# A change to a kernel

A Trainium2 kernel in raw Bass. Each change is traced through the code before it is run; then its result is given, and at the end why.

## The inputs

From the reference program:

~~~python
kernel_name = 'mk_adaln_ffn_d1_seqx_r4_66b874'
~~~

The reference program's inputs, by name, type and shape:

~~~text
x: float32 [4, 512, 512]
cond_2048: float32 [4, 512]
L0_cond_W_emb: float32 [512, 1024]
L0_cond_b_emb: float32 [1024]
L0_cond_g_norm: float32 [512]
L0_cond_W_qkv: float32 [512, 1536]
L0_cond_g_q: float32 [32]
L0_cond_g_k: float32 [32]
L0_cond_W_out: float32 [512, 512]
L0_ffn_ln1_w: float32 [512]
L0_ffn_ln2_w: float32 [512]
L0_ffn_kv_d_w: float32 [512, 128]
L0_ffn_q_d_w: float32 [512, 128]
L0_ffn_k_u_w: float32 [128, 256]
L0_ffn_v_u_w: float32 [128, 512]
L0_ffn_q_u_w: float32 [128, 256]
L0_ffn_rope_k_w: float32 [512, 256]
L0_ffn_rope_q_w: float32 [128, 256]
L0_ffn_o_w: float32 [512, 512]
L0_ffn_sh_gate: float32 [512, 256]
L0_ffn_sh_up: float32 [512, 256]
L0_ffn_sh_down: float32 [256, 512]
L0_ffn_r_gate: float32 [7, 512, 256]
L0_ffn_r_up: float32 [7, 512, 256]
L0_ffn_r_down: float32 [7, 256, 512]
L0_ffn_router_w: float32 [512, 7]
L0_ffn_router_b: float32 [7]
~~~

## The kernel

This version passes the check below. Parts that the changes do not touch are left out, as marked.

~~~python
from contextlib import ExitStack
import math
import numpy as np
import concourse.bass as bass
from concourse import mybir
F32 = mybir.dt.float32
F32R = mybir.dt.float32r
I32 = mybir.dt.int32
ALU = mybir.AluOpType
ACT = mybir.ActivationFunctionType
AX = mybir.AxisListType
P = 128
B, S, D = 4, 512, 512
NT, NC = S // P, D // P
H, DH = 16, 32
# ... lines 16 to 33 left out
NB = 2 * B
STEPS_H = H * NT
NSTEPS = NB * STEPS_H
# ... lines 37 to 45 left out
def before_heads(j):
    keys = [key for part in normalize(j) for key in part] + [("x", j, c) for c in range(NC)]
    square, norm, scale = normalize(j + 1)
    for n in range(2 * NT):
        keys += [("qk", j, n)] + ([("hsum", j, n - 1)] if n else [])
        keys += {2: square, 5: norm, 6: scale}.get(n, [])
    keys += [("hsum", j, 2 * NT - 1)] + [("hnorm", j, n) for n in range(4)] + [("hscale", j, 0, c) for c in "kq"]
    keys += [("v", j, t) for t in range(NT - 1)] + [("turn", j, 0, c) for c in "qk"] + [("v", j, NT - 1)]
    return keys + [("hscale", j, 1, c) for c in "kq"] + [("turn", j, 1, c) for c in "qk"]
def by_turns(k, p):
    return k == NB - 1 and p >= NPR - 2
def beside_heads(k):
    i, j, after, at = k - 1, k + 1, k + 2, {}
    def put(steps, keys):
        for m, key in zip(steps, keys):
            at.setdefault(m, []).append(key)
    each = lambda kind, b, n: [(kind, b, x) for x in range(n)]
    turns = lambda b, g: [("turn", b, g, c) for c in "kq"]
    hscales = lambda b, g: [("hscale", b, g, c) for c in "kq"]
    for b in (i, k):
        past = STEPS_H * (k - b)
        for p in range(NPR if b >= 0 else 0):
            if not by_turns(b, p):
                keys = [(11, ("sums", b, p))]
                if p % 2:
                    c = p // 2
                    last = b == NB - 1 and by_turns(b, p + 2)
                    keys += [(14, ("inverse", b, c)), (17, ("inverse_out", b, c)), (19, ("inverse_in", b, c)),
                             (22 if last else 24, ("divide", b, c)),
                             (23 if last else 25 if c else 31, ("o_split", b, c))]
                for m, key in keys:
                    if 0 <= STEPS_P * p + m - past < STEPS_H:
                        put((STEPS_P * p + m - past,), [key])
    if i >= 0:
        put((23, 27, 31, 35) if phase(j) == 1 else (25, 29, 33, 37), each("out", i, NT))
        if phase(i) == 2:
            put((28, 33, 36, 41), each("square2", i, NT))
            put((43, 43, 44, 44), each("norm2", i, 4))
            put((47, 47, 49, 49), each("scale2", i, NT))
            put((51, 52, 54, 55), each("x2", i, NC))
            put((59, 62), each("router", i, 2))
    if k == 0:
        put((12, 13, 15, 16), each("x", j, NC))
        for g, m in ((2, 1), (3, 9)):
            put((m, m + 1), hscales(0, g))
            put((m + 3, m + 5), turns(0, g))
    if j < NB and phase(j) == 1:
        for n, m in enumerate((17, 18, 20, 21, 23, 24, 26, 27) if k == 0 else (3, 5, 7, 11, 13, 15, 19, 21)):
            put((m, m + 2), [("qk", j, n), ("hsum", j, n)])
        put((30, 31, 32, 33) if k == 0 else (24, 25, 26, 27), each("hnorm", j, 4))
        put((26, 30, 33, 39) if k == B - 2 else (39, 47, 55, 59), each("v", j, NT))
        for g in range(NG):
            late = 3 if k == 0 and g == 0 else 0
            put((28, 29) if g == 0 and k else (33, 34) if g == 0 else (30 + 8 * g, 31 + 8 * g), hscales(j, g))
            put((32 + 8 * g + late, 34 + 8 * g + late), turns(j, g))
    elif j < NB:
        put((2, 5), [("kv_d", j), ("q_d", j)])
        for n in range(2 * NT):
            put((9 + 2 * n, 10 + 2 * n), [("qk", j, n), ("rope", j, n)])
        put((27, 31, 35, 39), each("v", j, NT))
        for g in range(NG):
            put((32 + 8 * g, 34 + 8 * g), turns(j, g))
    if after < NB:
        square, norm, scale = normalize(after)
        if phase(j) == 1:
            put((40, 41, 42, 43) if k == 0 else (24, 25, 28, 29), square)
            put((44, 45, 46, 47), norm)
            put((51, 52, 53, 54), scale)
        else:
            put((14, 16, 20, 22), square)
            put((26, 27, 28, 30), norm)
            put((31, 35, 36, 39), scale)
        put((60, 61, 62, 63), each("x", after, NC))
    if k == NB - 1:
        put((63,), [("back", k, NPR - 2)])
    if k == 0:
        put(range(40, 40 + NC), [("wo1", n) for n in range(NC)])
    if k == B - 2:
        put(range(57, 64), [("w2", n) for n in range(7)])
    if k == B:
        put(range(59, 63), [("wo2", n) for n in range(4)])
    if k == NB - 1:
        put((16,), [("upto", k)])
        put(range(50, 50 + NC + NI), [("ws", n) for n in range(NC + NI)])
    return at
# ... lines 131 to 136 stand in the diff
    k, m = divmod(M, STEPS_H)
    p, n = divmod(m, STEPS_P)
    return k, p, n % 2, n // 2
def head_of(p, side):
    return p // 2 * HPG + p % 2 + 2 * side
def slot_of(p, side):
    return p % 4 * 2 + side
def max_turn(M):
    p, m = divmod(M + TURN_AHEAD, STEPS_P)
    return p if m == 0 and 0 < p < NB * NPR else None
def loads_at(m):
    if m % STEPS_P:
        return ()
    q = m // STEPS_P + 3
    return (q // NPR, q % NPR),
def pair_done(M):
    m = M - (STEPS_P - 1) - LAG - 1
    return m // STEPS_P if m >= 0 and m % STEPS_P == 0 else None
IN_ORDER = list(FIRST) + [("max", 0)]
for M_ in range(NSTEPS):
    IN_ORDER += [("max", max_turn(M_))] if max_turn(M_) else []
    IN_ORDER += BESIDE[M_ // STEPS_H].get(M_ % STEPS_H, [])
IN_ORDER += AFTER
# ... lines 160 to 166 stand in the diff
NSHARED = B * NT
NROUTED = (2 * B * S - NR) // P + NR
NTILES = NSHARED + NROUTED
ROUTED = range(NSHARED, NTILES)
SPARE = P
def to_second(r):
    return r % 2 and r < NROUTED - 1
EXPERT_ORDER = (1, 3, 2, 4, 5, 6, 0)
BY_DVE = ((0, 0), (0, 1), (0, 2))
BY_POOL = [(e, c) for e in EXPERT_ORDER for c in range(3) if (e, c) not in BY_DVE]
PAY = 3
SMALL_AT, TILES_AT, TILES_SIZE = 1152, 8160, 24576
WEIGHTS_AT, SBUF_END = TILES_AT + TILES_SIZE, 229344
class Ring:
    def __init__(self, name, sem, banks, no=None):
        self.banks, self.n, self.no = banks, len(banks), no
        self.full = [sem(f"{name}_full{i}") for i in range(self.n)]
        self.free = [sem(f"{name}_free{i}") for i in range(self.n)]
    def item(self, m):
        return self.no[m] if self.no else m
    def bank(self, m):
        return self.banks[self.item(m) % self.n]
    def wait_free(self, eng, m):
        m = self.item(m)
        if m >= self.n:
            eng.wait_ge(self.free[m % self.n], m // self.n)
    def wait_full(self, eng, m):
        m = self.item(m)
        eng.wait_ge(self.full[m % self.n], m // self.n + 1)
    def wait_read(self, eng, m):
        m = self.item(m)
        eng.wait_ge(self.free[m % self.n], m // self.n + 1)
    def filled(self, ins, m):
        ins.then_inc(self.full[self.item(m) % self.n], 1)
    def cleared(self, ins, m):
        ins.then_inc(self.free[self.item(m) % self.n], 1)
def build(nc, x_d, cond_d, wemb_d, bemb_d, gnorm_d, wqkv_d, gq_d, gk_d, wout_d, ln1_d, ln2_d, kvd_d,
          qd_d, ku_d, vu_d, qu_d, rk_d, rq_d, ow_d, gate_d, up_d, down_d, rw_d, rb_d, cos_d, sin_d,
          out_d):
    dram = lambda name, shape: nc.dram_tensor(name, shape, F32, kind="Internal").ap()
    x1_s = dram("x1_s", (B, P, NT, D))
    acc_s = dram("acc_s", (B * S + SPARE, D))
    acc2_s = dram("acc2_s", (B * S + SPARE, D))
    x2_s = dram("x2_s", (B * S + SPARE, D))
    by_batch = lambda t: t[0:B * S].rearrange("(b t p) n -> b p t n", t=NT, p=P)
    split_s = dram("split_s", (NG, P, 4, S))
    inv_s = dram("inverse_s", (HPG, S))
    with ExitStack() as ctx:
        sem = lambda name: ctx.enter_context(nc.semaphore(name))
        psum = ctx.enter_context(nc.psum_tensor("psum", [P, 8, 512], F32))
        at = lambda name, where, shape, dt=F32: nc.alloc_sbuf_tensor_at(name, shape, dt, offset=where)
        class Strip:
            def __init__(self, where):
                self.where = where
            def __call__(self, name, shape, dt=F32):
                t = at(name, self.where, shape, dt)
                self.where += -(-math.prod(shape[1:]) * 4 // 32) * 32
                return t
        small = Strip(SMALL_AT)
        ident, identr = small("ident", [P, P]), small("identr", [P, P], F32R)
        below = small("below", [P, P])
        causal = small("causal", [P, S])
        vcol = small("vcol", [P, 38])
        logits = small("logits", [P, B * NT, NE])
        mask = small("mask", [P, P], F32R)
        modall = small("modall", [P, B, 2 * NC])
# ... lines 233 to 242 left out
        assert small.where <= TILES_AT
# ... lines 244 to 246 left out
        assert heads_.where == TILES_AT + TILES_SIZE
# ... lines 248 to 253 left out
        assert tiles.where == TILES_AT + TILES_SIZE
        first = Strip(WEIGHTS_AT)
        w1h, w1l = first("w1_hi", [P, NC, 3 * D], F32R), first("w1_lo", [P, NC, 3 * D], F32R)
        w1_raw = at("w1_raw", first.where - 4 * NC * 3 * D, [P, NC, 3 * D])
        o1h, o1l = first("wout_hi", [P, NC, D], F32R), first("wout_lo", [P, NC, D], F32R)
        o1_raw = at("wout_raw", first.where - 4 * NC * D, [P, NC, D])
        second = Strip(WEIGHTS_AT)
        w2h, w2l = second("w2_hi", [P, 3328], F32R), second("w2_lo", [P, 3328], F32R)
        w2_raw = at("w2_raw", second.where - 4 * 3328, [P, 3328])
# ... lines 263 to 265 left out
        o2_raw = at("wo_raw", second.where - 4 * NC * D, [P, NC, D])
        res = second("res", [P, NT, D])
        ln2row = second("ln2_row", [P, D])
        assert second.where <= first.where
# ... lines 270 to 277 left out
        oc = at("o_by_tokens", rest.where - 4 * S, [P, NT, P])
# ... lines 279 to 287 left out
        wemb = at("w_emb", rest.where - 4 * (2 * NT * RD + NT * 2 * H + S + 2 * NC * S), [P, NC, 2 * D])
        last_ = Strip(WEIGHTS_AT)
        esh, esl = last_("shared_hi", [P, NC + NI, 512], F32R), last_("shared_lo", [P, NC + NI, 512], F32R)
        es_raw = at("shared_raw", WEIGHTS_AT + 4 * (NC + NI) * 512, [P, NC + NI, 512])
# ... lines 292 to 294 left out
        ew_raw = [at(f"expert{e}_raw", er_lo_at + e * ew_size, [P, NC + NI, 512]) for e in range(NR)]
        assert rest.where <= last_.where <= SBUF_END
        work = Strip(last_.where - ew_size * 2 * NR)
        onehot = at("row_onehot", work.where, [P, 2, NT, P], F32R)
        passed = at("tile_ends_passed", work.where, [P, NROUTED, NR - 1])
# ... lines 300 to 316 left out
        assert work.where <= last_.where - ew_size * (2 * NR - 1)
# ... lines 318 to 393 left out
        def _(sp):
            def split_no(j, g):
                return NG * j + g + 1
            def store_k(j, g):
                ring.wait_read(sp, ("turn", j, g, "k"))
# ... lines 399 to 402 left out
            def store_q(j, g):
                if j < B:
                    sp.wait_ge(v_lo, VALUE_NO["turn", j, g, "q"] + 1)
                else:
                    ring.wait_read(sp, ("turn", j, g, "q"))
# ... lines 408 to 452 left out
                    ring.wait_full(sp, ("x", j - 1, NC - 1))
                if j < B:
                    src = x_d[j].rearrange("(t p) n -> p t n", p=P)
                else:
                    src = x1_s[j - B]
                    sp.wait_ge(y1_st, 16 * (j - B + 1))
                sp.dma_start(xt[:, :, :], src).then_inc(x_ld, 16)
            def store_x1(i):
                for t in (NT - 2, NT - 1):
                    ring.wait_read(sp, ("out", i, t))
                sp.dma_start(x1_s[i], yt[:, :, :]).then_inc(y1_st, 16)
            def load_residuals(i):
                if i > B:
                    ring.wait_full(sp, ("x2", i - 1, NC - 1))
                    sp.wait_ge(x2_st, 16 * (i - B))
                    sp.wait_ge(acc_st, 16 * (i - B))
                else:
                    sp.wait_ge(y1_st, 16 * B)
                sp.dma_start(yt[:, :, :], x_d[i - B].rearrange("(t p) n -> p t n", p=P)).then_inc(r_ld, 16)
                sp.dma_start(res[:, :, :], x1_s[i - B]).then_inc(r_ld, 16)
            def store_acc(i):
                sp.wait_ge(acc_ok, NT * (i - B + 1))
                sp.dma_start(by_batch(acc_s)[i - B], yt[:, :, :]).then_inc(acc_st, 16)
            def store_x2(i):
                sp.wait_ge(h_n, NT * (i - B + 1))
                sp.dma_start(by_batch(x2_s)[i - B], res[:, :, :]).then_inc(x2_st, 16)
            sp.dma_start(vrow[0:16, :], cond_d.rearrange("b (c p) -> (b c) p", p=P)).then_inc(v_ld, 16)
            for row, rows, src in ((16, 8, bemb_d), (24, 4, gnorm_d), (28, 4, ln1_d)):
                sp.dma_start(vrow[row:row + rows, :], src.rearrange("(c p) -> c p", p=P)).then_inc(v_ld, 16)
            for row, src in ((32, gq_d), (33, gk_d)):
                sp.dma_start(vrow[row:row + 1, :].rearrange("a (h d) -> a h d", d=DH),
                             src.rearrange("(a d) -> a d", a=1).unsqueeze(1).broadcast_to([1, HPG, DH])).then_inc(v_ld, 16)
            load_x(0)
            for n in range(2):
                sp.dma_start(wemb[:, 2 * n:2 * n + 2, :],
                             wemb_d.rearrange("(k p) n -> p k n", p=P)[:, 2 * n:2 * n + 2]).then_inc(wemb_ld, 16)
            for c in range(NC):
                sp.dma_start(w1_raw[:, c, :], wqkv_d[c * P:(c + 1) * P, :]).then_inc(w1_ld[c // 2], 16)
            sp.dma_start(rope[:, 0], cos_d.rearrange("(t p) r -> p t r", p=P)).then_inc(v2_ld, 16)
            sp.dma_start(rope[:, 1], sin_d.rearrange("(t p) r -> p t r", p=P)).then_inc(v2_ld, 16)
            sp.dma_start(rwt[:, :, 0:NR], rw_d.rearrange("(c p) e -> p c e", p=P)).then_inc(v2_ld, 16)
            sp.dma_start(rb[:, 0:NR], rb_d.rearrange("(a e) -> a e", a=1).broadcast_to([P, NR])).then_inc(v2_ld, 16)
            sp.dma_start(o1_raw[:, :, :], wout_d.rearrange("(c p) n -> p c n", p=P)).then_inc(o1_ld, 16)
            sp.wait_ge(c_ok, CONSTANTS)
            for t_ in (acc_s, acc2_s, x2_s):
                sp.dma_start(t_[B * S:, :], oh[:, 0, :].bitcast(F32)).then_inc(spare_set, 16)
            load_x(1)
            store_k(0, 0)
            place_first("k")
            store_q(0, 0)
            place_first("q")
            load_pair(0, 1)
            store_k(0, 1)
            store_q(0, 1)
            for q in (2, 3):
                load_pair(0, q)
            w2_parts = [(0, 128, kvd_d), (128, 128, qd_d), (256, 256, rk_d), (W2_KU, 256, ku_d), (W2_Q, 256, qu_d),
                        (W2_Q + 256, 256, rq_d), (W2_VU, 512, vu_d)]
            for k in range(NB):
                i, j = k - 1, k + 1
                for m in range(STEPS_H):
                    if max_turn(k * STEPS_H + m) is not None:
                        place_rows(max_turn(k * STEPS_H + m))
                    for key in BESIDE[k].get(m, ()):
                        if key[0] == "sums":
                            take_sums(*key[1:])
                        elif key[0] == "inverse_out":
# ... lines 520 to 526 stand in the diff
                        if k + next_ < NB and (k or m):
                            load_pair(k + next_, q)
                    if i >= B and m == 14:
                        load_residuals(i)
                    if m == (22 if k == 0 else 6) and k + 2 < NB:
                        load_x(k + 2)
                    if i >= 0 and phase(i) == 1 and m == (38 if k == B - 2 else 46):
                        store_x1(i)
                    if i >= 0 and phase(i) == 2 and m == 46:
                        store_acc(i)
                    if i >= 0 and phase(i) == 2 and m == 54:
                        store_x2(i)
                    if k == B - 2 and m in W2_LOADS:
                        if m == min(W2_LOADS):
                            ring.wait_full(sp, ("v", B - 1, NT - 1))
                        for n in W2_LOADS[m]:
                            to, width, src = w2_parts[n]
                            if to < W2_KU:
                                out = w2_raw[:, 0:W2_KU].rearrange("p (c n) -> p c n", c=NC)[:, :, to:to + width]
                                sp.dma_start(out, src.rearrange("(c p) n -> p c n", p=P)).then_inc(w2_ld, 16)
                            else:
                                sp.dma_start(w2_raw[:, to:to + width], src).then_inc(w2_ld, 16)
                    if k == B and m == 54:
                        ring.wait_full(sp, ("out", B - 1, NT - 1))
                        sp.dma_start(o2_raw[:, :, :], ow_d.rearrange("(c p) n -> p c n", p=P)).then_inc(o2_ld, 16)
                        sp.dma_start(ln2row[:, :], ln2_d.rearrange("(a n) -> a n", a=1).broadcast_to([P, D])).then_inc(o2_ld, 16)
                    if k == NB - 1 and m == 38:
                        ring.wait_full(sp, ("v", LAST, NT - 1))
                        for to, src in ((0, gate_d), (INNER, up_d)):
                            sp.dma_start(es_raw[:, 0:NC, to:to + INNER],
                                         src[0].rearrange("(c p) i -> p c i", p=P)).then_inc(es_ld, 16)
                        sp.dma_start(es_raw[:, NC:, :], down_d[0].rearrange("(c p) i -> p c i", p=P)).then_inc(es_ld, 16)
            load_residuals(LAST)
            def load_rows(i):
                if i >= 2:
                    sp.wait_ge(t_mm, i - 1)
                sp.dma_start(xg[:, i % 2, :], x2_s[i * P:(i + 1) * P, :]).then_inc(xg_ld[i % 2], 16)
            def store(i):
                sp.wait_ge(y_out, i + 1)
                sp.dma_start(acc2_s[i * P:(i + 1) * P, :], yb[:, i % 2, :]).then_inc(y_st[i % 2], 16)
            def load_expert(e):
                for at_, src in ((0, gate_d), (INNER, up_d)):
                    sp.dma_start(ew_raw[e][:, 0:NC, at_:at_ + INNER],
                                 src[1 + e].rearrange("(c p) i -> p c i", p=P)).then_inc(er_ld[e], 16)
                sp.dma_start(ew_raw[e][:, NC:, :], down_d[1 + e].rearrange("(c p) i -> p c i", p=P)).then_inc(er_ld[e], 16)
            for i in range(2):
                sp.wait_ge(x2_st, 16 * (B - 1))
                load_rows(i)
            sk.wait_full(sp, NSTEPS - 1)
            for i in range(2, 4):
                load_rows(i)
            load_expert(1)
            ring.wait_full(sp, ("out", LAST, NT - 1))
            load_expert(3)
            store_acc(LAST)
            store_x2(LAST)
            for s in range(NSHARED):
                if s + 4 < NSHARED:
                    if s + 4 == 3 * NT:
                        sp.wait_ge(x2_st, 16 * B)
                    load_rows(s + 4)
                store(s)
                if s == 0:
                    load_expert(2)
                if s == 2:
                    sp.wait_ge(acc_st, 16 * B)
                    load_expert(4)
# ... lines 594 to 616 left out
        def _(pe):
# ... lines 618 to 626 left out
            def turn(key, src):
# ... lines 628 to 635 left out
            def first_chunk_ready(c):
                pe.wait_ge(v_lo, VALUE_NO["x", 0, c] + 1)
# ... lines 638 to 646 left out
            def w2(at_, n):
                return w2h[:, at_:at_ + n], w2l[:, at_:at_ + n]
            def w2d(at_, n):
                return [w2(W2_D + c * 512 + at_, n) for c in range(NC)]
            def latent(n, t):
                return kqh[:, n, t * P:(t + 1) * P], kql[:, n, t * P:(t + 1) * P]
            def beside(key):
                kind, j, *at_ = key
                if kind == "x":
# ... lines 656 to 658 left out
                    turn(key, lambda t: xt[:, t, c * P:(c + 1) * P])
                elif kind == "kv_d":
# ... lines 661 to 665 left out
                elif kind == "q_d":
                    product(key, w2d(P, P), chans())
                elif kind == "qk":
                    t, c = divmod(at_[0], 2)
                    if j < B:
                        if at_[0] == 0 and j:
                            pe.wait_ge(v_lo, VALUE_NO["x", j, NC - 1] + 1)
                        product(key, tokens(t), w1(c * D, D), None if at_[0] or j else first_chunk_ready)
                    elif c == 0:
                        if t == 0:
                            for x in ("kv_d", "q_d"):
                                ring.wait_read(pe, (x, j))
                        product(key, [latent(1, t)], [w2(W2_Q, 512)])
                    else:
                        ring.wait_free(pe, key)
                        three(psum[:, ring.bank(key), 0:256], [latent(0, t)], [w2(W2_KU, 256)])
                        ring.filled(three(psum[:, ring.bank(key), 256:512], tokens(t), w2d(256, 256)), key)
                elif kind == "v":
# ... lines 684 to 686 left out
                    else:
                        product(key, [latent(0, t)], [w2(W2_VU, 512)])
                elif kind == "turn":
# ... lines 690 to 695 left out
                    turn(key, lambda t: qk[:, t, col:col + P])
# ... lines 697 to 705 left out
                elif kind == "turn_o":
# ... lines 707 to 709 left out
                    turn(key, lambda t: oc[:, t, :])
# ... lines 711 to 722 left out
                elif kind == "x2":
# ... lines 724 to 726 left out
                    turn(key, lambda t: res[:, t, c * P:(c + 1) * P])
# ... lines 728 to 733 left out
                elif kind == "router":
                    if at_[0] == 0:
                        for c in (NC - 2, NC - 1):
                            ring.wait_read(pe, ("x2", j, c))
# ... lines 738 to 778 left out
            def pv(M):
# ... lines 780 to 783 left out
                if M % STEPS_H == 0:
# ... lines 785 to 809 left out
            for M in range(NSTEPS + LAG):
                if M + LEAD < NSTEPS:
                    scores(M + LEAD)
                if M < NSTEPS:
# ... lines 814 to 819 left out
                if M < NSTEPS:
                    for key in BESIDE[M // STEPS_H].get(M % STEPS_H, ()):
                        if key in RING_NO:
                            beside(key)
            def tile_turn(i):
# ... lines 825 to 830 left out
                else:
                    sk.wait_read(pe, NSTEPS - 2 + i)
# ... lines 833 to 841 left out
            def gate_up(i, half):
                q = i % 2
                if half == 0:
# ... lines 845 to 857 left out
                    else:
                        sq.wait_read(pe, NSTEPS - 2 + i)
# ... lines 860 to 866 left out
            def turn_h(i):
# ... lines 868 to 871 left out
                elif i == 0:
                    sq.wait_read(pe, NSTEPS - 3)
# ... lines 874 to 877 left out
            def down(i):
# ... lines 879 to 882 left out
                else:
                    o.wait_read(pe, NB * NPR - 1)
# ... lines 885 to 912 left out
            for s in range(NTILES):
# ... lines 914 to 918 left out
                if s == X2_SLOT:
                    beside(("x2", LAST, 0))
                    beside(("x2", LAST, 1))
                if s == ROUTER_SLOT:
                    beside(("router", LAST, 0))
                for n in TABLE_MID.get(s, ()):
# ... lines 925 to 929 left out
                for n in TABLE_LATE.get(s, ()):
                    table_product(n)
                down(s)
                if s == X2_SLOT:
                    beside(("x2", LAST, 2))
                    beside(("x2", LAST, 3))
# ... lines 936 to 938 left out
        def _(act):
# ... lines 940 to 946 left out
            def hi_of_value(key, out):
                n = VALUE_NO[key]
                act.wait_ge(v_ok, n + 1)
                copy(out, vs[:, n % 2, :]).then_inc(v_hi, 1)
            def beside(key):
# ... lines 952 to 977 left out
                elif kind == "x2":
                    c, = at_
                    hi_of(key, xh[:, c, :])
                elif kind == "kv_d":
                    hi_of(key, kqh[:, 0, :])
                elif kind == "q_d":
# ... lines 984 to 997 left out
                elif kind == "v":
                    t, = at_
                    if j >= 2:
                        act.wait_ge(pv_mm, STEPS_H * (j - 1))
                    ring.cleared(copy(vals[j % 2][:, t, :, 0:DH], bank_of(key).rearrange("p (h d) -> p h d", d=DH)), key)
                elif kind == "turn":
# ... lines 1004 to 1025 left out
                    act.dma_start(stack[DH * role:DH * role + DH, FIRST_SIDE[c], 1, :].bitcast(F32),
                                  split[2 * DH:3 * DH, FIRST_PARTS[c][role], :].bitcast(F32)).then_inc(stack_ld[0], 16)
            def max_rows(p):
                key = ("max", p)
                ring.cleared(copy(mrow[DH * (p % 2):DH * (p % 2) + 2 * NT, :], bank_of(key)[0:2 * NT, 0:P]), key)
            def pair_out(p):
                act.wait_ge(pv_mm, STEPS_P * (p + 1))
                if p % 2:
                    act.wait_ge(sums_ld[1], 32 * (p // 2))
                    act.wait_ge(heads_mv, 32 * (p // 2))
                    to = ev
                else:
                    if p >= 4:
                        act.wait_ge(o_lo, p // 2 - 1)
                    to = raw[:, p // 2 % 2, :]
                o.cleared(copy(to[0:OW, :], psum[0:OW, o.bank(p), :]), p)
            def weights(key):
                kind, n = key
                if kind == "wo1":
                    act.wait_ge(o1_id, n + 1)
                    copy(o1h[:, n, :], o1_raw[:, n, :]).then_inc(o1_hi, 1)
                elif kind == "w2":
                    at_, width = W2_CUT[n]
                    if n < NC:
                        act.wait_ge(w2_sc, n + 1)
                    else:
                        act.wait_ge(w2_ld, 7 * 16)
                    copy(w2h[:, at_:at_ + width], w2_raw[:, at_:at_ + width]).then_inc(w2_hi, 1)
                elif kind == "wo2":
                    act.wait_ge(o2_ld, 32)
                    copy(o2h[:, n, :], o2_raw[:, n, :]).then_inc(o2_hi, 1)
                else:
                    act.wait_ge(es_ld, 48)
                    copy(esh[:, n, :], es_raw[:, n, :]).then_inc(es_hi, 1)
            act.wait_ge(vT, 1)
            for t in range(NT):
                beside(FIRST[t])
            act.wait_ge(c_ok, CONSTANTS)
            copy(identr[:, :], ident[:, :]).then_inc(r_ok, 1)
            copy(mask[:, :], vs[:, 0, 0:P]).then_inc(r_ok, 1)
            act.wait_ge(m_ok, MEMORY)
            for c in range(NC):
                act.wait_ge(w1_ld[c // 2], 32)
                copy(w1h[:, c, :], w1_raw[:, c, :]).then_inc(w1_hi, 1)
            for key in FIRST[NT:]:
                beside(key)
                if key == ("turn", 0, 0, "k"):
                    ring.wait_read(act, key)
                    place_first("k")
                    act.wait_ge(v_lo, VALUE_NO["turn", 0, 0, "q"] + 1)
                    place_first("q")
                if key == ("v", 0, 0):
                    act.wait_ge(rw_ok, 1)
                    copy(rwh[:, :, :], rwt[:, :, :]).then_inc(rw_hi, 1)
            max_rows(0)
            ring.wait_read(act, ("max", 0))
            act.dma_start(stack[XSTACK:XSTACK + 1, 0, 0:2, :].bitcast(F32).rearrange("a h (t c) -> a (h t) c", c=P),
                          mrow[0:2 * NT, :].bitcast(F32)).then_inc(rows_ld[0], 16)
            for M in range(NSTEPS):
                k, m = divmod(M, STEPS_H)
                sk.wait_full(act, M)
                if M >= NX:
                    act.wait_ge(pv_mm, M - NX + 1)
                lo = head_step(M)[3] * P if phase(k) == 2 else 0
                sk.cleared(nc.scalar.activation(probs[:, M % NX, lo:S], psum[:, sk.bank(M), lo:S], ACT.Exp, scale=SCALE), M)
                if pair_done(M) is not None:
# ... lines 1092 to 1098 stand in the diff
                        beside(key)
            pair_out(NB * NPR - 1)
            def split_expert(e, c):
                if c == 0:
                    act.wait_ge(er_ld[e], 48)
                    if e == 0:
                        act.wait_ge(experts_known, 1)
                    if e == 2:
                        act.wait_ge(x2_st, 16 * B)
                nc.scalar.activation(erh[:, e, 2 * c:2 * c + 2, :], ew_raw[e][:, 2 * c:2 * c + 2, :],
                                     ACT.Copy).then_inc(er_hi, 1)
            def hi_of_x(i):
                act.wait_ge(t_mm, i + 1)
                if i >= 2:
                    act.wait_ge(g_mm, i - 1)
                nc.scalar.activation(xth[:, i % 2].rearrange("p c t -> p (c t)"), psum[:, XB[i % 2], :],
                                     ACT.Copy).then_inc(x_hi, 1)
            def silu(i):
                act.wait_ge(g_mm, i + 1)
                if i >= 2:
                    act.wait_ge(h_v, i - 1)
                nc.scalar.activation(sg[:, i % 2, :], psum[:, GB[i % 2], 0:INNER], ACT.Silu).then_inc(g_silu, 1)
            def hi_of_h(i):
                act.wait_ge(h_mm, i + 1)
                if i >= 2:
                    act.wait_ge(y_mm, i - 1)
                q = i % 2
                nc.scalar.activation(hth[:, q].rearrange("p n t -> p (n t)"), psum[:, HB, q * INNER:(q + 1) * INNER],
                                     ACT.Copy).then_inc(h_hi, 1)
            def shared_out(i):
                q = i % 2
                act.wait_ge(y_mm, i + 1)
                if i >= 2:
                    act.wait_ge(y_st[q], 16 * (i // 2))
                nc.scalar.activation(yb[:, q, :], psum[:, YB, :], ACT.Copy, scale=1.0 / SCALING).then_inc(y_out, 1)
            hi_of_x(0)
            hi_of_x(1)
            beside(("turn_o", LAST, NC - 1))
            silu(0)
            for t in range(NT):
                beside(("square2", LAST, t))
            for s in range(NTILES):
                hi_of_h(s)
                if s + 2 < NTILES:
                    hi_of_x(s + 2)
                if s == X2_SLOT:
                    beside(("x2", LAST, 0))
                    beside(("x2", LAST, 1))
                if s + 1 < NTILES:
                    silu(s + 1)
                if s == X2_SLOT:
                    beside(("x2", LAST, 2))
                    beside(("x2", LAST, 3))
                for e, c in HI_EARLY.get(s, ()):
                    split_expert(e, c)
                if s < NSHARED:
                    shared_out(s)
                if s == CHOOSE_SLOT - 1:
                    act.wait_ge(lg_ok, B)
                    nc.scalar.activation(tied[:, :, :], logits[:, :, :], ACT.Exp, scale=-1.0).then_inc(g_exp, 1)
                for e, c in HI_LATE.get(s, ()):
                    split_expert(e, c)
        @block.gpsimd
        def _(pool):
            nc.gpsimd.memset(ident[:, :], 0.0).then_inc(c_ok, 1)
            nc.gpsimd.memset(vs[:, :, 0:P], 0.0).then_inc(c_ok, 1)
# ... lines 1165 to 1177 left out
            def lo_of_value(key, hi, out):
                n = VALUE_NO[key]
                pool.wait_ge(v_hi, n + 1)
                nc.gpsimd.tensor_tensor(out, vs[:, n % 2, :], hi.bitcast(F32), ALU.subtract).then_inc(v_lo, 1)
            def beside(key):
# ... lines 1183 to 1186 left out
                elif kind == "turn" and j < B and at_[1] == "q":
                    lo_of_value(key, split[:, 0, :], split[:, 1, :])
                elif kind == "qk" and j < B:
# ... lines 1190 to 1195 left out
                    if at_[0] == 0:
                        pool.wait_ge(v_lo, sum(x in VALUE_NO for x in IN_ORDER[:IN_ORDER.index(key)]))
# ... lines 1198 to 1219 left out
            def weights(key):
# ... lines 1221 to 1225 left out
                elif kind == "w2":
# ... lines 1227 to 1244 left out
            for k in range(NB):
                for m in range(STEPS_H):
                    for key in BESIDE[k].get(m, ()):
                        if key[0] in ("wo1", "w2", "wo2", "ws"):
# ... lines 1249 to 1297 left out
        def _(dve):
# ... lines 1299 to 1324 left out
            def value(key, s1, s2):
                n = VALUE_NO[key]
# ... lines 1327 to 1336 left out
            def beside(key):
# ... lines 1338 to 1352 left out
                elif kind == "x2":
                    c, = at_
                    lo_of(key, xh[:, c, :], xl[:, c, :])
                elif kind in ("kv_d", "q_d"):
                    n = ("kv_d", "q_d").index(kind)
# ... lines 1358 to 1393 left out
                elif kind == "turn":
# ... lines 1395 to 1446 left out
                elif kind == "upto":
                    ring.wait_full(dve, key)
                    bank = ring.bank(key)
                    glink(V.tensor_copy(upto[:, :], psum[:, bank, 0:P]))
                    glink(V.tensor_scalar(tok1[:, :], upto[:, 0:B * NT], float(P), 1.0, ALU.mult, ALU.add))
                    glink(V.tensor_scalar(spare1[:, :], psum[:, bank, P:P + 1], float(B * S + 1), None, ALU.add))
                    glink(V.tensor_tensor(tok1[:, :], tok1[:, :], psum[:, bank, P:P + 1].broadcast_to([P, B * NT]), ALU.add))
                    dve.sem_inc(ring.free[RING_NO[key] % 2], 1)
                    glink(V.tensor_copy(payload[:, :, :, 0], tok1[:, :].unsqueeze(1).broadcast_to([P, 2, B * NT])))
                    glink(V.memset(counts[0][:, :, :], 0.0))
                    glink(V.memset(counts[1][:, 0:8, :], 0.0))
                    glink(V.memset(counts[2][:, 0:8, :], 0.0))
                    for t_ in ends:
                        glink(V.memset(t_[:, 0:8], 0.0))
                    assert glink.n == STEP_CONST
                elif kind == "router":
                    ring.wait_full(dve, key)
                    if at_[0] == 0:
                        ring.cleared(V.tensor_copy(junk[0:NE, :], psum[0:NE, ring.bank(key), :]), key)
                    else:
                        V.tensor_tensor(logits[:, (j - B) * NT:(j - B + 1) * NT, :],
                                        psum[:, ring.bank(key), 0:NT * NE].rearrange("p (t e) -> p t e", e=NE),
                                        rb[:, :].unsqueeze(1).broadcast_to([P, NT, NE]), ALU.add).then_inc(lg_ok, 1)
                        dve.wait_ge(lg_ok, j - B + 1)
                        dve.sem_inc(ring.free[RING_NO[key] % 2], 1)
            def maximum(M):
                k, q, side, t = head_step(M)
                sq.wait_full(dve, M)
                c = side * NT + t
                out = nmax[:, M // STEPS_P % 2, c:c + 1]
                if phase(k) == 1:
                    sq.cleared(V.tensor_reduce(out, psum[:, sq.bank(M), :], AX.X, ALU.max, negate=True), M)
                else:
                    x = psum[:, sq.bank(M), 0:(t + 1) * P]
                    sq.cleared(V.tensor_tensor_reduce(out=x, in0=x, in1=causal[:, (NT - 1 - t) * P:], scale=-1.0, scalar=-NEG,
                                                      op0=ALU.add, op1=ALU.min, accum_out=out), M)
            for n in range(2):
                V.memset(vals[n][:, :, :, :], 1.0).then_inc(m_ok, 1)
            V.memset(stack[XSTACK:XSTACK + 1, 1, :, :].bitcast(F32), 1.0).then_inc(m_ok, 1)
            V.memset(psum[DH:HALF, o.banks[0], :], 0.0).then_inc(m_ok, 1)
            dve.wait_ge(vT, 1)
            link(V.tensor_copy(vcol[:, 0:34], psum[:, 2, 0:34]))
            link(V.tensor_tensor(gqk[:, :], vcol[:, 32:33], vcol[:, 33:34], ALU.mult))
            link(V.memset(rwt[:, :, NR:NE], 0.0))
            link(V.memset(rb[:, NR:NE], 0.0))
            for key in FIRST[NT:3 * NT]:
                beside(key)
            for c in range(NC):
                dve.wait_ge(w1_hi, c + 1)
                V.tensor_tensor(w1l[:, c, :], w1_raw[:, c, :], w1h[:, c, :].bitcast(F32), ALU.subtract).then_inc(w1_lo, 1)
            dve.wait_ge(mod_mm, 1)
            link(V.tensor_tensor(modall[:, :, :], psum[:, 3, 0:2 * NC * B].rearrange("p (m b) -> p b m", b=B),
                                 vcol[:, 16:16 + 2 * NC].unsqueeze(1).broadcast_to([P, B, 2 * NC]), ALU.add))
            link(V.scalar_tensor_tensor(out=modall[:, :, 0:NC], in0=modall[:, :, 0:NC], scalar=1.0,
                                        in1=vcol[:, 24:24 + NC].unsqueeze(1).broadcast_to([P, B, NC]),
                                        op0=ALU.add, op1=ALU.mult))
            dve.wait_ge(r_ok, 2)
            for key in FIRST[3 * NT:]:
                beside(key)
                if key == ("hnorm", 0, 3):
                    dve.wait_ge(v2_ld, 64)
                    dve.sem_inc(rw_ok, 1)
                if key == ("turn", 0, 0, "k"):
                    dve.wait_ge(rw_hi, 1)
                    V.tensor_tensor(rwl[:, :, :], rwt[:, :, :], rwh[:, :, :].bitcast(F32), ALU.subtract).then_inc(rw_lo, 1)
            for M in range(LEAD):
                maximum(M)
            for M in range(NSTEPS):
                if M + LEAD < NSTEPS:
# ... lines 1516 to 1522 stand in the diff
                                dve.wait_ge(w2_ld, 7 * 16)
                                w = w2_raw[:, n * 512:(n + 1) * 512]
                                V.tensor_scalar(w, w, vcol[:, 28 + n:29 + n], None, ALU.mult).then_inc(w2_sc, 1)
                        elif key[0] not in ("wo1", "wo2", "ws"):
                            beside(key)
                    if k == LAST and m == 1:
                        ring.wait_full(dve, ("v", LAST, NT - 1))
                        V.memset(ones[:, :], 1.0).then_inc(ones_ok, 1)
            def lo_of_x(i):
                dve.wait_ge(x_hi, i + 1)
                V.tensor_tensor(xtl[:, i % 2].rearrange("p c t -> p (c t)"), psum[:, XB[i % 2], :],
                                xth[:, i % 2].rearrange("p c t -> p (c t)").bitcast(F32), ALU.subtract).then_inc(x_lo, 1)
            def hidden(i):
                q = i % 2
                dve.wait_ge(g_silu, i + 1)
                if i >= 2:
                    dve.wait_ge(h_mm, i - 1)
                V.tensor_tensor(hv[:, q, :], psum[:, GB[q], INNER:], sg[:, q, :], ALU.mult).then_inc(h_v, 1)
            def lo_of_h(i):
                q = i % 2
                dve.wait_ge(h_hi, i + 1)
                V.tensor_tensor(htl[:, q].rearrange("p n t -> p (n t)"), psum[:, HB, q * INNER:(q + 1) * INNER],
                                hth[:, q].rearrange("p n t -> p (n t)").bitcast(F32), ALU.subtract).then_inc(h_lo, 1)
            def tile_out(i):
                q, r = i % 2, ROUTED.index(i)
                dve.wait_ge(y_mm, i + 1)
                if r < 2:
                    dve.wait_ge(y_st[q], 16 * (NSHARED // 2))
                else:
                    dve.wait_ge(y_added[q], 16 * (r // 2))
                V.tensor_scalar(yb[:, q, :], psum[:, YB, :], w_of[:, r:r + 1], None, ALU.mult).then_inc(y_out, 1)
            def take_best(k):
                pr, ti = prob[:, :, 0:NR], tied[:, :, 0:NR]
                glink(V.tensor_reduce(best[:, k, :], pr, AX.X, ALU.max))
                glink(V.tensor_tensor(ti, pr, over_last(best[:, k, :], NR), ALU.is_equal))
                glink(V.scalar_tensor_tensor(out=ti, in0=over_tokens(upto_p[:, 0:NR], NR), scalar=-float(NR), in1=ti,
                                            op0=ALU.add, op1=ALU.mult))
                glink(V.tensor_reduce(low[:, :], ti, AX.X, ALU.min))
                glink(V.scalar_tensor_tensor(out=top[:, k, :, 0:NR], in0=over_tokens(upto_p[:, 0:NR], NR), scalar=-float(NR),
                                            in1=over_last(low[:, :], NR), op0=ALU.add, op1=ALU.is_equal))
            def choose_first():
                glink(V.tensor_copy(upto_p, upto[:, :]))
                dve.wait_ge(g_exp, 1)
                glink(V.tensor_scalar(tied[:, :, :], tied[:, :, :], 1.0, None, ALU.add))
                glink(V.reciprocal(prob[:, :, :], tied[:, :, :]))
                take_best(0)
                pr = prob[:, :, 0:NR]
                glink(V.scalar_tensor_tensor(out=pr, in0=top[:, 0, :, 0:NR], scalar=-2.0, in1=pr, op0=ALU.mult, op1=ALU.add))
                assert glink.n == STEP_FIRST
            def choose_second():
                take_best(1)
                glink(V.tensor_tensor(counts[0][:, 8:, 0:NR], top[:, 0, :, 0:NR], top[:, 1, :, 0:NR], ALU.add))
                at_ = 0
                for d in (1, 2, 4, 8):
                    src, at_ = counts[at_], 2 if at_ == 1 else 1
                    glink(V.tensor_tensor(counts[at_][:, 8:, :], src[:, 8:, :], src[:, 8 - d:8 - d + B * NT, :], ALU.add))
                assert glink.n == STEP_COUNTED
            def weigh_and_place():
                glink(V.tensor_tensor(wsum[:, 0, :], best[:, 0, :], best[:, 1, :], ALU.add))
                glink(V.reciprocal(wsum[:, 1, :], wsum[:, 0, :]))
                glink(V.scalar_tensor_tensor(out=wtop[:, :, :], in0=best[:, :, :], scalar=1.0 / SCALING,
                                            in1=wsum[:, 1, :].unsqueeze(1).broadcast_to([P, 2, B * NT]),
                                            op0=ALU.mult, op1=ALU.mult))
                glink(V.tensor_copy(payload[:, :, :, 1].bitcast(F32R), wtop[:, :, :]))
                glink(V.tensor_tensor(payload[:, :, :, 2], wtop[:, :, :], payload[:, :, :, 1], ALU.subtract))
                dve.wait_ge(g_mm_r, 1)
# ... lines 1589 to 1598 left out
                assert glink.n == STEP_PLACED
            def find_slots():
# ... lines 1601 to 1607 left out
                assert glink.n == STEP_SLOTS
            def chunk_of(n):
                return n // B, slice(n % B * NT, n % B * NT + NT)
            def chunk_tiles(n):
# ... lines 1612 to 1614 left out
                assert glink.n == step_chunk(n - 1)
# ... lines 1616 to 1619 left out
            def chunk_rows(n):
# ... lines 1621 to 1623 left out
                assert glink.n == step_chunk(n)
# ... lines 1625 to 1653 left out
            for s in range(NTILES):
# ... lines 1655 to 1660 left out
                if s == X2_SLOT:
                    beside(("x2", LAST, 0))
                    beside(("x2", LAST, 1))
# ... lines 1664 to 1674 left out
                if s == X2_SLOT:
                    beside(("x2", LAST, 2))
                    beside(("x2", LAST, 3))
# ... lines 1678 to 1730 left out
def kernel(**inputs):
# ... lines 1732 to 1741 left out
    for name in _INS:
        a = np.ascontiguousarray(data[name])
        arrays[f"in_{name}_dram"] = a
        args.append(nc.dram_tensor(f"in_{name}_dram", a.shape, mybir.dt.from_np(a.dtype), kind="ExternalInput").ap())
    args.append(nc.dram_tensor("out_dram", (B, S, D), F32, kind="ExternalOutput").ap())
# ... lines 1747 to 1749 left out
~~~

## The check

Each version is built for the chip and then run in the instruction-level simulator with its race detector on. The run must end, and the outputs must be finite and agree with the reference within bounds. A version can fail by a data race, a semaphore race, a deadlock, NaN or inf, wrong values, a read of memory that it has not written, or a refusal by the build. The simulator fills memory that was never written with NaN and refuses most reads of bytes that still belong to an earlier tile.

## Change 1, to the kernel above

~~~diff
--- before.py
+++ after.py
@@ -131,6 +131,24 @@
 FIRST = before_heads(0)
 BESIDE = [beside_heads(k) for k in range(NB)]
 LAST = NB - 1
+def is_value(key):
+    return key[0] in ("x", "turn") and key[1] < B and key[-1] != "k"
+def later(engine, key):
+    if engine == "ACT":
+        return LAG_VALUE if is_value(key) else 0
+    if key[0] == "w2":
+        return LAG_W2
+    return LAG_LO if key[0] in ("x", "turn", "kv_d", "q_d", "x2") and not is_value(key) else 0
+def steps_of(engine):
+    at = {}
+    for k in range(NB):
+        for m in range(STEPS_H):
+            for key in BESIDE[k].get(m, ()):
+                at.setdefault(k * STEPS_H + m + later(engine, key), []).append(key)
+    assert max(at) < NSTEPS
+    return at
+LAG_VALUE, LAG_LO, LAG_W2 = 1, 1, -2
+ACT_STEPS, DVE_STEPS = steps_of("ACT"), steps_of("DVE")
 AFTER = [("back", LAST, NPR - 1), ("turn_o", LAST, NC - 1)] + [("out", LAST, t) for t in range(NT)]
 AFTER += [("square2", LAST, t) for t in range(NT)] + [("x2", LAST, c) for c in range(NC)] + [("router", LAST, n) for n in range(2)]
 def head_step(M):
@@ -160,7 +178,7 @@
 def numbered(kinds):
     return {key: n for n, key in enumerate(x for x in IN_ORDER if kinds(x))}
 RING_NO = numbered(lambda x: x[0] in ("max", "x", "qk", "v", "turn", "kv_d", "q_d", "back", "turn_o", "out", "x2", "router", "upto"))
-VALUE_NO = numbered(lambda x: x[0] in ("x", "turn") and x[1] < B and x[-1] != "k")
+VALUE_NO = numbered(is_value)
 HI_NO = numbered(lambda x: x[0] in ("kv_d", "q_d", "turn_o", "x2") or x[0] in ("x", "turn") and x not in VALUE_NO)
 DIVIDED = [(k, c) for k in range(NB) for c in range(NC) if not by_turns(k, 2 * c)]
 NV = len(VALUE_NO)
@@ -520,7 +538,7 @@
                             store_inverse(*key[1:])
                         elif key[0] == "inverse_in":
                             load_inverse(*key[1:])
-                    for key in BESIDE[k].get(m - 2, ()):
+                    for key in BESIDE[k].get(m - 3, ()):
                         if key[0] == "turn":
                             {"k": store_k, "q": store_q}[key[3]](*key[1:3])
                     for next_, q in loads_at(m):
@@ -1092,7 +1110,7 @@
                     pair_out(pair_done(M))
                 if max_turn(M) is not None:
                     max_rows(max_turn(M))
-                for key in BESIDE[k].get(m, ()):
+                for key in ACT_STEPS.get(M, ()):
                     if key[0] in ("wo1", "w2", "wo2", "ws"):
                         weights(key)
                     else:
@@ -1516,7 +1534,7 @@
                     maximum(M + LEAD)
                 if M < NSTEPS:
                     k, m = divmod(M, STEPS_H)
-                    for key in BESIDE[k].get(m, ()):
+                    for key in DVE_STEPS.get(M, ()):
                         if key[0] == "w2":
                             n = key[1]
                             if n < NC:
~~~

### Trace

1. Hunks in order.
   - Hunk 1 adds `is_value`, `later`, `steps_of` and the tables `ACT_STEPS` and `DVE_STEPS`. ACT does value keys one step later. DVE does non-value "x", "turn", "kv_d", "q_d" and "x2" one step later, and "w2" two steps earlier.
   - Hunk 2 rewrites `VALUE_NO` with the same predicate.
   - Hunk 3 moves the SP stores of turned k and q from `BESIDE[k].get(m - 2)` to `m - 3`. It touches `split`, `split_s` and the store semaphores.
   - Hunks 4 and 5 make ACT and DVE iterate over the new tables.
   - No buffer, bank or shape changes.

2. Does the new table code build? `later` reads `LAG_VALUE`, `LAG_LO` and `LAG_W2`, which are bound just before `steps_of` is called. `B`, `NB` and `STEPS_H` come earlier. `assert max(at) < NSTEPS`: NSTEPS = 8·64 = 512. The last key of k=7 is ("back", 7, NPR-2) at m=63, which has no lag, giving 511. The x keys at 60..63 exist only for `after < NB`, so k ≤ 5. The assert holds. `VALUE_NO` is unchanged, because `is_value` is the same expression.

3. Can the changed order miscount the in-order semaphores? `steps_of` walks m upward, so a lagged key of step s enters list s+1 ahead of that step's own keys. The HI_NO kinds other than "turn_o" all get the same DVE lag of 1. "turn_o" appears only in AFTER, outside these tables. Values keep lag 0 on DVE and a common lag of 1 on ACT, so `v_ok`, `v_hi` and `v_lo` keep VALUE_NO order. This closes.

4. Can the two-bank ring stall, given that `ring.free[RING_NO[key] % 2]` shows two banks? A lagged key of step s is cleared by DVE at s+1, after `maximum(s+1+LEAD)`. That needs PE's `scores(s+1+LEAD)`, the first thing PE does in step s+1. The stall needs item n+2 to be requested already in PE step s.
   - k=0, m=12: x(1,0) and turn(0,3,k) share the step, and x(1,1) is at 13. The item two after the lagged turn is at 13 or later, even with a max item between.
   - k=2, m=60..63: x(4,c) stands one per step, and kv_d is at m=2 of k=3.
   - k=5: x2 at 51, 52, 54, 55, and router at 59. x2 at 55 is cleared at 56, before the router's `ring.wait_read`.

   No step holds a lagged item followed by two more ring items, so this closes too.

5. "w2" on DVE, k=2: steps 57..63 become 55..61. DVE first waits `w2_ld` 7·16. W2_LOADS is left out. The SP loads wait for v(3,3), which is at m=39. By m=55 SP has had to wait only for turns of at most step 52. The multiply in `w2_raw` stays ordered by `w2_ld` before and by `w2_sc` before the ACT copy. Nothing printed fails here.

6. SP stores at `m - 3` against the loads in the same loop. In SP program order within one m, stores come first, then `for next_, q in loads_at(m)` issues `load_pair(k + next_, q)`. `loads_at(m)` gives q = m//STEPS_P + 3 when m is a multiple of STEPS_P. There are 64 steps per batch and 8 pairs (two per chunk c, four chunks), so STEPS_P is 8.
   - General batch j = k+1: turns are at 32+8g and 34+8g, so q is stored at m = 37+8g. Pair 0 is loaded at m=40 and group 0 is stored at 37. Pair 2 is loaded at 56 and group 1 is stored at 45. Pair 4 is loaded at m=8 of the next k and group 2 was stored at 53. Each store comes first.
   - k=0, j=1, g=0 with `late = 3`: turn k is at 35 and turn q at 37, so the stores fall at 38 and 40. Pair (1,0) is loaded at m=40. The store loop stands above the load loop, so it is still in order, with no slack.

7. Now batch 0, whose groups 2 and 3 are turned inside k=0: `for g, m in ((2, 1), (3, 9))` with `put((m + 3, m + 5), turns(0, g))`. `turns` yields k then q.
   - Group 3: k at 12, q at 14. Stores fall at SP m=15 and 17. Its first pair, 6, is loaded at q=6, m=24. Ordered.
   - Group 2: k at 4, q at 6. Before the change the stores were at m=6 and m=8. Now they are at m=7 and m=9.
   - `loads_at(8)`: q = 8//8 + 3 = 4, yielding (0, 4). The guard `k + next_ < NB and (k or m)` is true, so `load_pair(0, 4)` is issued at m=8.

8. Does pair 4 need group 2? `head_of(4, side)` = 4//2·HPG + 0 + 2·side = 8 + 2·side, that is heads 8 and 10. With HPG = 4 these are in group 2. The q data of group 2 reaches the load only through `store_q(0, 2)`. In the new program that call is at m=9, after the load at m=8. In the old program both were at m=8 with the store first.

9. What happens then? The body of `load_pair` is left out. `split_no(j, g)`, NG·j+g+1, numbers the stores one per group, as a wait count for the stored groups would. For (0,2) that count is 3. The Trainium skill's DMA page says a DMA that reads what an earlier one wrote must wait on its completion semaphore, since queue order gives nothing. The earlier, race-free version therefore needs such a wait in the load for q of group 2.

   With that wait, SP blocks at m=8 for a store that only SP issues, at m=9. SP cannot advance. Pair 4's stack is never loaded, PE's scores of pair 4 (M from 32) stop, and ACT, DVE and Pool stop behind it. Without such a wait, the load would read `split_s` bytes not yet written, but the passing version would then have raced as well.

10. Weighing. The ring, the counters, w2 and the table assert close. The certain finding is the SP order inversion at k=0, m=8, the same on every schedule. It ends as a self-wait of SP, so the simulator would stop with engines waiting. A race or an unwritten read is the lesser possibility, because the wait line itself is not printed. The forecast is a deadlock.

Verdict before the run: it deadlocks (chance of passing: 4 in 100).

### Result

The version deadlocked.

~~~text
DeadlockException: Deadlock detected!
simulate(): machine quiescent with 9 timeline(s) still parked — deadlock:
  Core 0: SP waits for an instruction of its own.
  Core 0: SP is stuck at I-236 (DMACopy, kernel.py:436): split_q_stored (Sem146) is 32 and must be >= 48. SP I-240 (DMACopy, kernel.py:426) would add 16, but comes 3 instructions after this wait, on the same engine; 29 more instructions would add to it.
  Core 0: PL is stuck at I-15192 (TensorTensor, kernel.py:1199): value_hi (Sem136) is 9 and must be >= 10. ACT I-11909 (Activation, kernel.py:959) would add 1, but comes 1 instruction after I-11908, where ACT is stuck; 22 more instructions would add to it.
  Core 0: PE is stuck at I-2115 (EventSemaphore, just before kernel.py:774): stack_loaded0 (Sem147) is 240 and must be >= 288. SP I-236 (DMACopy, kernel.py:436) would add 16, but SP is stuck at it; 86 more instructions would add to it.
  Core 0: ACT is stuck at I-11908 (EventSemaphore, just before kernel.py:959): split_q_stored (Sem146) is 32 and must be >= 48. SP I-240 (DMACopy, kernel.py:426) would add 16, but comes 3 instructions after I-236, where SP is stuck; 29 more instructions would add to it.
  Core 0: DVE is stuck at I-16168 (TensorReduce, kernel.py:1496): scores_full2 (Sem175) is 10 and must be >= 11. PE I-2116 (Matmult, kernel.py:774) would 
~~~

## Trying a fix

Steps 7 to 9 found it: SP I-236 waits for `split_q_stored` 48 while it is 32; I-240, three instructions later on SP, adds the 16. Group 2's store must precede pair 4's load at m=8; `m - 2` restores that and keeps the ACT and DVE lags.

~~~diff
--- before.py
+++ after.py
@@ -539,5 +539,5 @@
                         elif key[0] == "inverse_in":
                             load_inverse(*key[1:])
-                    for key in BESIDE[k].get(m - 3, ()):
+                    for key in BESIDE[k].get(m - 2, ()):
                         if key[0] == "turn":
                             {"k": store_k, "q": store_q}[key[3]](*key[1:3])
~~~

`store_q(0, 2)` returns to m=8, above the load loop, and every other SP store regains its old order. A store now follows the lagged split by one step instead of two, yet its wait on `v_lo` or the ring still guards it, and the lagged work needs no later SP instruction that is printed. The remaining risk is the earlier "w2" work, because `W2_LOADS` is left out, or a race that the deadlock hid. Chance of passing: 80 in 100.

The patched version passed the check.

The run confirms that the store order alone held the version up: the patched version passes with the ACT and DVE lags (it was not run on a chip). The patch cures the fault and adds no order beyond that of the version before the change. It gives up hunk 3, so a q store whose hi copy lags (a batch below `B`) comes one step, not two, after that copy. The forecast's doubt about the left-out `W2_LOADS` did not come true.

## Why change 1 failed

A wait that one queue issues can be met only by an increment that is issued before it on that queue, or from elsewhere. Before the change, `m - 2` put the store and the load in the same step, and the store loop's place above the load loop kept them in order.

A chip would be harmed too (not run): the Trainium skill's DMA page says a semaphore wait happens on the issuing sequencer before dispatch, so SP could never reach the later store.

The trace in hindsight. The forecast was right, and by the true cause; steps 7 to 9 decided it. Step 9 is false in one detail: "ACT, DVE and Pool stop behind it", with PE's scores as the link. ACT is stuck directly on `split_q_stored`, and Pool behind ACT; only DVE waits for PE's scores. Step 9 inferred the wait in the left-out `load_pair`; the message confirms it. Step 5 rested on the left-out `W2_LOADS`, and its "only for turns" is false, though harmless: by m=55 SP has also waited, in `store_x1(1)` at m=38, for the "out" items of steps 31 and 35. The patched version keeps the new tables and lags, so it passed with what steps 2 to 5 closed.

To carry over. When an instruction that increments a semaphore is moved later on its queue, or a wait is moved earlier, recount every special schedule as well as the general one. Check that no wait issued before the increment on that queue needs it, directly or through another engine.
